# A change to a kernel

A Trainium2 kernel in raw Bass. Each change is traced through the code before it is run; then its result is given, and at the end why.

## The inputs

From the reference program:

~~~python
kernel_name = 'mk_xattn_ffn_d1_seqx_r4_693b3c'
~~~

The reference program's inputs, by name, type and shape:

~~~text
x: float32 [8, 512, 256]
ctx_1024: float32 [8, 512, 256]
L0_xattn_Wq: float32 [256, 256]
L0_xattn_Wkv: float32 [256, 512]
L0_xattn_Wout: float32 [256, 256]
L0_xattn_bout: float32 [256]
L0_ffn_q_node_w: float32 [15, 256]
L0_ffn_q_node_b: float32 [15]
L0_ffn_q_w1: float32 [16, 256, 64]
L0_ffn_q_b1: float32 [16, 64]
L0_ffn_q_w2: float32 [16, 64, 256]
L0_ffn_q_b2: float32 [16, 256]
L0_ffn_k_node_w: float32 [15, 256]
L0_ffn_k_node_b: float32 [15]
L0_ffn_k_w1: float32 [16, 256, 64]
L0_ffn_k_b1: float32 [16, 64]
L0_ffn_k_w2: float32 [16, 64, 256]
L0_ffn_k_b2: float32 [16, 256]
L0_ffn_v_node_w: float32 [15, 256]
L0_ffn_v_node_b: float32 [15]
L0_ffn_v_w1: float32 [16, 256, 64]
L0_ffn_v_b1: float32 [16, 64]
L0_ffn_v_w2: float32 [16, 64, 256]
L0_ffn_v_b2: float32 [16, 256]
~~~

## The kernel

This version passes the check below. Parts that the changes do not touch are left out, as marked.

~~~python
from contextlib import ExitStack
import concourse.bass as bass
from concourse import mybir
F32 = mybir.dt.float32
F32R = mybir.dt.float32r
BF16 = mybir.dt.bfloat16
ALU = mybir.AluOpType
ACT = mybir.ActivationFunctionType
AX = mybir.AxisListType
P = 128
B, N, D = 8, 512, 256
H = 16
DH = D // H
# ... lines 14 to 16 left out
KC = D // P
J = 2 * N
JT = J // P
LEAVES, LEAF_W, NODES = 16, 64, 15
BR = 3
HID = LEAVES * LEAF_W
HT = HID // P
PARTS = 3
PAIRS = ((0, 0), (0, 1), (1, 0), (1, 1), (0, 2), (2, 0))
SK = len(PAIRS) * DH
VW = DH + 1
BIG = 1e30
EPS = 1e-5
SCALE1 = float(DH) ** -0.5
SCALE2 = float(D) ** -0.5
UNITS = G * JT
STILES = H * T
LEAD = 28
S_PER_UNIT = (3, 2, 2, 2, 2, 2, 1, 1)
TAIL = STILES - G * sum(S_PER_UNIT)
STACK = 2 * len(PAIRS)
# ... lines 38 to 45 stand in the diff
def unit_tiles(u, more):
    return row_tiles(LEAD + sum(S_PER_UNIT) * (u // JT) + sum(S_PER_UNIT[:u % JT]), S_PER_UNIT[u % JT], more)
def tail_tile(part):
    return divmod(STILES + LEAD - TAIL + part, STILES)
def uses_d(more):
    keys = []
    for u in range(UNITS):
        keys += [("s",) + n for n in unit_tiles(u, more)]
        if u % JT == 1 and u > JT:
            keys += [("oT", u // JT - 1)]
        if more and u in FRONT_AT:
            keys += [FRONT_AT[u]]
    if not more:
        return keys + [("oT", G - 1), ("dT",), ("out", 0), ("out", 1)]
    s = [("s",) + tail_tile(n) for n in range(TAIL)]
    return keys + [("oT", G - 1)] + s[:2] + [("dT",)] + s[2:] + [("out", 0), ("out", 1)]
V_KEYS = [("v", n) for n in range(len(V_TILES))]
def uses_a(more):
    keys = []
    for u in range(UNITS):
        if u + 1 < UNITS or more:
            keys += [("e", (u + 1) % UNITS, h) for h in range(HG)]
        if u % JT == M_AT and (u // JT + 1 < G or more):
            keys += [("m", (u // JT + 1) % G)]
    return keys + (V_KEYS if more else [])
def chain_steps(where):
# ... lines 72 to 80 left out
    for u in range(UNITS):
        for n in unit_tiles(u, more):
            steps += mx(n)
        if u % JT == 1 and u > JT:
            steps += [("oT", u // JT - 1)]
        if more and u == STATS_AT:
# ... lines 87 to 95 left out
class Order:
    def __init__(self, before, batch, last):
        self.per, first = len(batch), len(before)
        self.number = {"before": {key: n for n, key in enumerate(before)},
                       "batch": {key: first + n for n, key in enumerate(batch)},
                       "last": {key: first + n for n, key in enumerate(last)}}
        for where, keys in (("before", before), ("batch", batch), ("last", last)):
# ... lines 103 to 105 left out
class Ring(Order):
# ... lines 107 to 112 left out
    def wait_free(self, engine, at, key, emptied, source=None):
        number = self.number[at[0]]
        if source is not None and number[source] > number[key] - self.slots:
# ... lines 116 to 120 left out
CHAIN = Order(*(chain_steps(where) for where in ("before", "batch", "last")))
# ... lines 122 to 137 left out
def program(nc, x, ctx, wq, wkv, wout, bout, ffn, c_ident, c_mask, c_path, c_flip, out):
    keep = ExitStack()
    with keep:
        def sem(name):
            return keep.enter_context(nc.semaphore(name))
        def sb(name, shape, dt=F32):
            return keep.enter_context(nc.sbuf_tensor(name, shape, dt))
        x1_dram = nc.dram_tensor("x1_dram", (B, N, D), F32, kind="Internal").ap()
# ... lines 146 to 153 left out
        nb = sb("nb", [96, 1])
        gates = sb("gates", [P, N], BF16)
        half = sb("half", [P, T])
        carrier_v = sb("carrier_v", [P, 1])
        st, mv = sb("st", [P, T, 6]), sb("mv", [P, T, 2])
        ve, rstd = sb("ve", [P, T]), sb("rstd", [P, T])
        work = sb("work", [P, 7 * T * D])
        x1n = work[:, 6144:7168].rearrange("p (t d) -> p t d", t=T)
        raw2 = [work[:, 2048 * n:2048 * (n + 1)] for n in (0, 1, 2, 0)]
        ps_d = keep.enter_context(nc.psum_tensor("ps_d", [P, 2, 1024], F32))
        ps_a = keep.enter_context(nc.psum_tensor("ps_a", [P, 3, 512], F32))
        ps_o = keep.enter_context(nc.psum_tensor("ps_o", [P, 512], F32))
        d_full, d_done = sem("d_full"), sem("d_done")
        a_full, a_done = sem("a_full"), sem("a_done")
        h_full, h_done = sem("h_full"), sem("h_done")
        f_full, f_done = sem("f_full"), sem("f_done")
        h_high, f_high = sem("h_high"), sem("f_high")
        x_loaded, ctx_loaded = sem("x_loaded"), sem("ctx_loaded")
        wq_loaded, wkv_loaded, wout_loaded = sem("wq_loaded"), sem("wkv_loaded"), sem("wout_loaded")
# ... lines 173 to 182 stand in the diff
        max_split, mrow_stacked = sem("max_split"), sem("mrow_stacked")
        masked, pv_done, pv_copied = sem("masked"), sem("pv_done"), sem("pv_copied")
# ... lines 185 to 190 stand in the diff
        var2, rstd2_done, yn_done, gates_done = sem("var2"), sem("rstd2_done"), sem("yn_done"), sem("gates_done")
        stored = sem("stored")
        def first_column(jt):
            return 0 if jt < T else P * (jt - T)
        def rows_of(array, b):
            return array[bass.ds(b, 1)].rearrange("o (t p) d -> p (o t) d", p=P)
        def tiles(t):
            return slice(P * t, P * (t + 1))
        def flat(array):
            return array.rearrange("p a b -> p (a b)")
        def both(array, *index):
            return tuple(array[(slice(None), part) + index] for part in (0, 1))
        def product(pe, dst, pairs, first=True, last=True):
            passes = [(w[i], m[j]) for w, m in pairs for i, j in ((1, 0), (0, 1), (0, 0))]
            for n, (w, m) in enumerate(passes):
                mm = pe.matmul(dst, w, m, start=first and n == 0, stop=last and n == len(passes) - 1)
            return mm
        def turn_rows(pe, dst, src):
            for k in range(KC):
# ... lines 210 to 222 left out
        def low_part(dve, low, src, high):
            return dve.tensor_tensor(low, src, high.bitcast(F32), ALU.subtract)
        def statistics(dve, src, var, signal, at, link, name="ln"):
            for t in range(T):
                last = dve.bn_stats(st[:, t, :], src[:, t, :])
            link(at, (name, 0), last)
            dve.memset(carrier_v[:, 0:1], 0.0)
            for t in range(T):
                last = dve.bn_aggr(mv[:, t, :], st[:, t, :])
            link(at, (name, 1), last)
            dve.tensor_scalar(var[:, :], mv[:, :, 1], EPS, None, ALU.add).then_inc(signal, 1)
        def normalise(dve, src, dst, signal):
            for t in range(T):
                last = dve.tensor_scalar(dst[:, t, :], src[:, t, :], mv[:, t, 0:1], rstd[:, t:t + 1],
                                         ALU.subtract, ALU.mult)
            last.then_inc(signal, 1)
        with ExitStack() as es:
# ... lines 240 to 242 left out
            x_in = work[:, 4608:5632].rearrange("p (t d) -> p t d", t=T)
            xn = work[:, 5632:6656].rearrange("p (t d) -> p t d", t=T)
            ctx_in = sb1("ctx_in", [P, T, D])
            res = sb1("res", [P, T, D])
            xnT = sb1("xnT", [P, 2, KC, N], F32R)
            cT = sb1("cT", [P, 2, KC, N], F32R)
            oT = cT
# ... lines 250 to 253 left out
            ks = sb1("ks", [P, H, J], BF16)
            v_sb = sb1("v_sb", [P, JT, H, VW])
# ... lines 256 to 262 left out
            bias = sb1("bias", [P, D])
# ... lines 264 to 273 left out
            o_flat = flat(o_sb[:, :, :])
# ... lines 275 to 288 left out
            def _(sp):
                def load(dst, src, signal):
                    sp.dma_start(dst, src).then_inc(signal, 16)
                load(x_in, rows_of(x, 0), x_loaded)
                load(identf[:, :], c_ident, ident_loaded)
                load(ctx_in[:, :, :], rows_of(ctx, 0), ctx_loaded)
                load(maskf, c_mask, const_loaded)
                load(path[:, :], c_path, const_loaded)
                load(flip[:, :], c_flip, const_loaded)
                load(bias[:, :], bout.partition_broadcast(P), const_loaded)
                sp.wait_ge(raw_zeroed, 2)
                for r in range(BR):
                    node_w, node_b, w1_d, b1_d, w2_d, b2_d = ffn[r]
                    for copy in range(2):
                        at = 32 * r + NODES * copy
                        load(noderaw[at:at + NODES, :], node_w, raw_loaded)
                        load(nb[at:at + NODES, :], node_b.rearrange("(n o) -> n o", o=1), raw_loaded)
                    load(b1raw[HT * r:HT * (r + 1), :], b1_d.rearrange("(t a) h -> t (a h)", a=2), raw_loaded)
                    for k in range(PARTS):
                        load(b2raw[LEAVES * k:LEAVES * (k + 1), r, :], b2_d, raw_loaded)
                def stack(g):
                    rows = slice(HG * DH * (g % 2), HG * DH * (g % 2 + 1))
                    heads = slice(HG * g, HG * (g + 1))
                    for n, (qp, kp) in enumerate(PAIRS):
                        terms = slice(DH * n, DH * (n + 1))
                        f = g // 2
                        load(qs[terms, heads, :], parts[rows, qp, 0, N * f:N * (f + 1)], stacked[g])
                        load(ks[terms, heads, :], parts[rows, kp, 1 + f, :], stacked[g])
                def max_rows(at, g):
                    sp.wait_ge(a_done, RING_A.count(at, ("m", g)))
                    for k in range(2):
                        load(qs[SK + k:SK + k + 1, HG * g:HG * (g + 1), :],
                             mrow[HG * k:HG * (k + 1), :], mrow_stacked)
# ... lines 322 to 327 stand in the diff
                sp.wait_ge(pool_setup, 3)
                for k in range(PARTS):
                    load(mk[SK + k:SK + k + 1, :, :], b1p[k], bias_rows)
                    load(b2s[LEAVES * k:LEAVES * (k + 1), :, :], b2p[k][LEAVES * k:LEAVES * (k + 1)], bias_rows)
                stack(1)
                sp.wait_ge(parts_done, 3)
                stack(2)
                max_rows(("before", 0), 0)
# ... lines 336 to 342 stand in the diff
                    load(ctx_in[:, :, :], rows_of(ctx, b + 1), ctx_loaded)
                    max_rows(at, 1)
                    max_rows(at, 2)
                    sp.wait_ge(parts_done, 3 * b + 5)
                    stack(0)
                    sp.wait_ge(pv_done, UNITS * b + 2 * JT)
                    stack(1)
                    max_rows(at, 3)
                    sp.wait_ge(pv_done, UNITS * b + 3 * JT)
                    stack(2)
                    max_rows(at, 0)
# ... lines 354 to 365 stand in the diff
                load_w1(sp, raw2[0], 1, raw2_loaded)
                load_w2(sp, raw2[1], 1, raw2_loaded)
                load_w1(sp, raw2[2], 2, raw2_loaded)
                store(at)
                sp.wait_ge(x1_stored, 16 * B)
            @block.gpsimd
            def _(pool):
                for n, (dst, value) in enumerate(((noderaw, 0.0), (nb[:, :], 0.0))):
                    pool.memset(dst, value).then_inc(raw_zeroed, 1)
# ... lines 375 to 381 stand in the diff
                        pool.wait_ge(var1, 1)
                        pool.tensor_tensor(rstd[:, :], ve[:, :], half[:, :], ALU.pow).then_inc(rstd1_done, 1)
                        pool.wait_ge(rstd1_done, 1)
# ... lines 385 to 396 stand in the diff
                        pool.wait_ge(a_done, RING_A.count(at, ("e", u, HG - 1)))
                        pool.tensor_tensor(carrier_p[:, u:u + 1], half[:, 0:1], half[:, 0:1], ALU.add)
                        c = first_column(u % JT)
                        tile = probs[:, u % 3, :, c:c + P]
                        pool.affine_select(tile, tile, [[0, HG], [1, P]], ALU.is_ge, 0.0, base=0,
                                           channel_multiplier=-1).then_inc(masked, 1)
                def third_part(b, n):
                    pool.wait_ge(part2_done, 3 * b + n + 1)
                    pool.tensor_tensor(parts[:, 2, n, :], rest[:, :], parts[:, 1, n, :],
# ... lines 406 to 423 stand in the diff
            @block.scalar
            def _(act):
                def high(at, key, dst, signal):
                    act.wait_ge(d_full, RING_D.count(at, key))
                    act.activation(dst, d_slot(at, key), ACT.Copy).then_inc(signal, 1)
                def weight_high(n):
                    raw, split, loaded = weights[n]
                    act.wait_ge(loaded, 32 if loaded is w1q_loaded else 16)
                    act.activation(flat(split[:, 0, :, :]), raw, ACT.Copy).then_inc(w_high, 1)
                def exps(at, u):
                    own, u, later = at, u % UNITS, u // UNITS
                    c = first_column(u % JT)
                    for h in range(HG):
                        act.wait_ge(a_full, RING_A.count(own, ("e", u, h)))
                        if h == 0 and (u >= 3 or later):
                            act.wait_ge(pv_done, UNITS * (at[1] + later) + (u - 2 if u >= 3 else -1))
                        act.activation(probs[:, u % 3, h, c:N], a_slot(own, ("e", u, h))[:, c:N], ACT.Exp,
                                       scale=SCALE1).then_inc(a_done, 1)
                def max_row(at, g, sent):
                    act.wait_ge(a_full, RING_A.count(at, ("m", g)))
                    if sent is not None:
                        act.wait_ge(mrow_stacked, 32 * sent)
                    act.activation(mrow[:, :], a_slot(at, ("m", g))[0:2 * HG, 0:N // 2].bitcast(BF16),
                                   ACT.Copy).then_inc(a_done, 1)
                def front(at, key):
                    if key == ("xT",):
                        high(at, key, flat(xnT[:, 0, :, :]), x_high)
                    elif key == ("cT",):
                        high(at, key, flat(cT[:, 0, :, :]), c_high)
                    else:
                        high(at, key, parts[:, 0, FRONT.index(key) - 2, :], part1_done)
                def values(at, n):
# ... lines 456 to 458 left out
                    act.activation(v_sb[:, first:first + count, :, 0:DH], src, ACT.Copy).then_inc(a_done, 1)
                def attention(at, more):
                    b = at[1]
                    for u in range(UNITS):
                        if u + 1 < UNITS or more:
                            exps(at, u + 1)
                        if u % JT == M_AT and (u // JT + 1 < G or more):
                            g = u // JT + 1
                            max_row(at, g % G, G * b + g)
                        if more and u in FRONT_AT:
                            front(at, FRONT_AT[u])
                        if u % JT == JT - 1:
                            g = u // JT
# ... lines 472 to 474 left out
                            act.activation(pv_sb[:, :], ps_o[:, :], ACT.Copy).then_inc(pv_copied, 1)
# ... lines 476 to 478 left out
                    high(at, ("dT",), flat(oT[:, 0, :, :]), heads_high)
# ... lines 480 to 487 left out
                weight_high(0)
                weight_high(1)
# ... lines 490 to 494 left out
                act.activation(node[:, 0, :, :].rearrange("p k n -> p (k n)"), ps_o[:, 0:KC * 96],
                               ACT.Copy).then_inc(node_high, 1)
                weight_high(2)
                weight_high(3)
                act.wait_ge(w_split, 4)
                load_w2(act, raw_ffn, 0, w2q_loaded)
                weight_high(4)
# ... lines 502 to 506 left out
                with act.Fori(0, B - 1) as b:
                    attention(("batch", b), True)
                attention(("last", B - 1), False)
            @block.vector
            def _(dve):
# ... lines 512 to 519 left out
                def weight_low(n):
                    raw, split, loaded = weights[n]
                    dve.wait_ge(w_high, n + 1)
                    low_part(dve, flat(split[:, 1, :, :]), raw, flat(split[:, 0, :, :])).then_inc(w_split, 1)
                def stats_1(at, b):
                    dve.wait_ge(x_loaded, 16 * (b + 1))
                    statistics(dve, x_in, ve, var1, at, link)
                def normalise_1(b):
                    dve.wait_ge(rstd1_done, b + 1)
                    normalise(dve, x_in, xn, xn_done)
                def row_max(at, tile):
# ... lines 531 to 535 left out
                    if n % (HG * T) == HG * T - 1:
# ... lines 537 to 539 left out
                        dve.tensor_tensor(mx2[:, g, :, 1, :], rowmax[:, g, :, :], mx2[:, g, :, 0, :],
                                          ALU.subtract).then_inc(max_split, 1)
                def normalise_heads(at, g):
                    s = take(at, ("oT", g))[:, 0:N].rearrange("p (t h c) -> p t h c", t=T, h=HG)
                    link(at, ("oT", g), dve.reciprocal(rinv[:, g, :, :], s[:, :, :, DH]))
                    dst = o_sb[:, :, HG * DH * g:HG * DH * (g + 1)].rearrange("p t (h c) -> p t h c", h=HG)
                    dve.tensor_tensor(dst, s[:, :, :, 0:DH],
                                      rinv[:, g, :, :].unsqueeze(3).broadcast_to([P, T, HG, DH]),
                                      ALU.mult).then_inc(d_done, 1)
                def low(at, key, split, signal, value):
                    s = take(at, key)
                    dve.wait_ge(signal, value)
                    low_part(dve, flat(split[:, 1, :, :]), s, flat(split[:, 0, :, :])).then_inc(d_done, 1)
                def front(at, key, b):
                    if key == ("xT",):
                        low(at, key, xnT, x_high, b + 1)
                    elif key == ("cT",):
                        low(at, key, cT, c_high, b + 1)
                    else:
                        s, n = take(at, key), FRONT.index(key) - 2
                        dve.wait_ge(part1_done, 3 * b + n + 1)
                        if n > 0:
                            dve.wait_ge(parts_done, 3 * b + n)
                        dve.tensor_tensor(rest[:, :], s, parts[:, 0, n, :], ALU.subtract).then_inc(d_done, 1)
                        done(at, key)
                        dve.tensor_copy(parts[:, 1, n, :], rest[:, :]).then_inc(part2_done, 1)
                def attention(at, more):
                    b = at[1]
                    for u in range(UNITS):
                        for tile in unit_tiles(u, more):
                            row_max(at, tile)
                        if u % JT == 1 and u > JT:
                            normalise_heads(at, u // JT - 1)
                        if more and u in FRONT_AT:
                            front(at, FRONT_AT[u], b + 1)
                        if more and u == STATS_AT:
                            stats_1(at, b + 1)
                        if more and u == NORM_AT:
                            normalise_1(b + 1)
                        if not more and u == 3 * JT + 1:
# ... lines 580 to 592 left out
                    dve.wait_ge(res_done, b + 1)
                    for c in range(2):
                        s = take(at, ("out", c)).rearrange("p (t d) -> p t d", d=D)[:, 0:2, :]
                        rows = res[:, 2 * c:2 * c + 2, :]
                        dve.tensor_tensor(rows, rows, s, ALU.add).then_inc(d_done, 1)
# ... lines 598 to 601 left out
                weight_low(0)
                weight_low(1)
# ... lines 604 to 610 left out
                low_part(dve, node[:, 1, :, :].rearrange("p k n -> p (k n)"), ps_o[:, 0:KC * 96],
                         node[:, 0, :, :].rearrange("p k n -> p (k n)")).then_inc(node_done, 1)
                weight_low(2)
                weight_low(3)
                dve.wait_ge(raw_loaded, 16 * BR * 8)
                for name, raw, rem, p3 in (("b2", b2raw, b2rem, b2p), ("b1", b1raw, b1rem, b1p)):
                    link(at0, (name, 0), dve.tensor_copy(p3[0], raw))
                    link(at0, (name, 1), dve.tensor_tensor(rem, raw, p3[0], ALU.subtract))
                    link(at0, (name, 2), dve.tensor_copy(p3[1], rem))
                    last = dve.tensor_tensor(p3[2], rem, p3[1], ALU.subtract)
                    if name == "b2":
                        link(at0, (name, 3), last)
                last.then_inc(bias_split, 1)
                for n in range(HG * T):
                    row_max(at0, (0, n))
                dve.tensor_scalar(mk[0:SK, :, :].rearrange("p t (a c) -> p (t a) c", a=2),
                                  path[:, :].unsqueeze(2).broadcast_to([SK, BR * LEAVES, LEAF_W]), BIG, None,
                                  ALU.mult).then_inc(dve_setup, 1)
                for k in range(PARTS):
                    last = dve.tensor_copy(ohm[0:SK, :, LEAVES * k:LEAVES * (k + 1)],
                                           path[:, :].rearrange("p (r l) -> p r l", r=BR))
                last.then_inc(dve_setup, 1)
                for n in range(HG * T, LEAD):
                    row_max(at0, (0, n))
                weight_low(4)
                with dve.Fori(0, B - 1) as b:
                    attention(("batch", b), True)
                attention(("last", B - 1), False)
            @block.tensor
            def _(pe):
# ... lines 641 to 646 left out
                def row_scores(at, tile):
# ... lines 648 to 652 left out
                    q = qs[0:SK, h, tiles(t)]
                    pe.matmul(s[:, 0:N], q, ks[0:SK, h, 0:N], start=True, stop=True)
                    c = N + P * t
                    pe.matmul(s[:, N:c + P], q, ks[0:SK, h, N:c + P], start=True, stop=False)
# ... lines 657 to 664 left out
                def key_scores(at, u, heads):
                    if u % JT == 0 and heads[0] == 0:
                        pe.wait_ge(mrow_stacked, 32 * (G * at[1] + u // JT + 1))
                    u = u % UNITS
                    g, jt = u // JT, u % JT
                    c = first_column(jt)
                    for h in heads:
                        s = open_a(at, ("e", u, h))
                        pe.matmul(s[:, c:N], ks[0:SK + 2, HG * g + h, tiles(jt)], qs[0:SK + 2, HG * g + h, c:N],
                                  start=True, stop=True).then_inc(a_full, 1)
                def weigh(at, u):
                    g, jt = u // JT, u % JT
                    c = first_column(jt)
                    b = at[1]
                    if jt == 0 and g > 0:
                        pe.wait_ge(pv_copied, G * b + g)
                    if u == 0:
                        pe.wait_ge(a_done, RING_A.per * b + len(RING_A.number["before"]))
                    elif jt < T:
                        pe.wait_ge(a_done, RING_A.count(at, ("e", u, HG - 1)))
                    else:
                        pe.wait_ge(masked, G * T * b + T * g + jt - T + 1)
                    for h in range(HG):
                        mm = pe.matmul(ps_o[32 * h:32 * h + VW, c:N], v_sb[:, jt, HG * g + h, :],
                                       probs[:, u % 3, h, c:N], start=(jt == 0), stop=(jt == JT - 1))
                    mm.then_inc(pv_done, 1)
# ... lines 691 to 696 left out
                def front(at, key, b):
                    if key == ("xT",):
                        pe.wait_ge(xn_done, b + 1)
                        mm = turn_rows(pe, open_d(at, key), xn)
                    elif key == ("cT",):
                        pe.wait_ge(ctx_loaded, 16 * (b + 1))
                        mm = turn_rows(pe, open_d(at, key), ctx_in)
                    elif key == ("q",):
                        if at[0] != "before":
                            pe.wait_ge(stacked[G - 1], 16 * STACK * b)
                        s = open_d(at, key, ("xT",))
                        for f in range(2):
                            mm = product(pe, s[:, N * f:N * (f + 1)],
                                         [(both(wq_sb, k, tiles(f)), both(xnT, k, slice(0, N))) for k in range(KC)])
                    else:
                        s, f = open_d(at, key, ("cT",)), key[1]
                        for c, src in enumerate((cT, xnT)):
                            mm = product(pe, s[:, N * c:N * (c + 1)],
                                         [(both(wkv_sb, k, tiles(f)), both(src, k, slice(0, N))) for k in range(KC)])
                    mm.then_inc(d_full, 1)
                def values(at, n):
                    s = open_a(at, ("v", n))
                    for i, tile in enumerate(V_TILES[n]):
                        src = (cT, xnT)[tile // T]
                        mm = product(pe, s[:, D * i:D * (i + 1)],
                                     [(both(src, k, tiles(tile % T)), both(wkv_sb, k, slice(D, 2 * D)))
                                      for k in range(KC)])
                    mm.then_inc(a_full, 1)
                def attention(at, more):
                    b = at[1]
# ... lines 727 to 732 stand in the diff
                                row_scores(at, tile)
                        if u % JT == M_AT and (u // JT + 1 < G or more):
                            g = u // JT + 1
# ... lines 736 to 742 stand in the diff
                        values(at, 0)
                        values(at, 1)
                    turn_heads(at, G - 1)
                    if more:
                        for n in range(2):
                            values(at, 2 + n)
                            row_scores(at, tail_tile(n))
                    turn_rows(pe, open_d(at, ("dT",), ("oT", G - 1)), o_sb).then_inc(d_full, 1)
                    if more:
                        for n in range(2, 4):
                            values(at, 2 + n)
                            row_scores(at, tail_tile(n))
                    for c in range(2):
                        s = open_d(at, ("out", c), ("dT",))
                        for k2 in range(2):
                            mm = product(pe, s[:, D * k2:D * (k2 + 1)],
                                         [(both(oT, k, tiles(2 * c + k2)), both(wout_sb, k, slice(0, D)))
                                          for k in range(KC)])
                        mm.then_inc(d_full, 1)
                at0 = ("before", 0)
                pe.wait_ge(ident_loaded, 16)
                front(at0, ("cT",), 0)
                front(at0, ("xT",), 0)
                pe.wait_ge(w_split, 1)
                front(at0, ("q",), 0)
                pe.wait_ge(w_split, 2)
                front(at0, ("k", 0), 0)
                front(at0, ("k", 1), 0)
                for n in range(len(V_TILES)):
                    values(at0, n)
                pe.wait_ge(raw_loaded, 16 * BR * 8)
                pe.wait_ge(dve_setup, 1)
# ... lines 775 to 786 stand in the diff
                    s = open_a(at0, ("e", 0, h))
                    pe.matmul(s, ks[0:SK + 2, h, tiles(0)], qs[0:SK + 2, h, :],
                              start=True, stop=True).then_inc(a_full, 1)
                pe.wait_ge(node_done, 1)
                pe.wait_ge(dve_setup, 5)
                pe.wait_ge(bias_rows, 16 * 2 * PARTS)
                with pe.Fori(0, B - 1) as b:
                    attention(("batch", b), True)
                attention(("last", B - 1), False)
        with ExitStack() as es:
            def sb2(name, shape, dt=F32):
                return es.enter_context(nc.sbuf_tensor(name, shape, dt))
            p2 = work[:, 0:2048].rearrange("p (t n) -> p t n", t=T)
            res = work[:, 2048:3072].rearrange("p (t d) -> p t d", t=T)
            w1 = [w1q] + [sb2(f"w1{r}", [P, 2, KC, HID], F32R) for r in "kv"]
            w2 = [w2q] + [sb2(f"w2{r}", [P, 2, HT, D], F32R) for r in "kv"]
            splits = [w1[1], w2[1], w1[2], w2[2]]
            yT = sb2("yT", [P, 2, KC, N], F32R)
            hidden = sb2("hidden", [P, 2, HT, N], F32R)
# ... lines 806 to 818 left out
            def _(sp):
                def load(dst, src, signal):
                    sp.dma_start(dst, src).then_inc(signal, 16)
                sp.wait_ge(w2_split, 1)
                load(raw2[3].rearrange("p (t d) -> p t d", t=HT),
                     ffn[2][4].rearrange("(t a) h d -> (a h) t d", a=2), last_loaded)
                def store(at):
                    sp.wait_ge(f_done, RING_F.count(at, ("y", 1)))
                    load(rows_of(out, at[1]), res, stored)
                sp.wait_ge(w2_split, 2)
                load(res, rows_of(x1_dram, 0), res_loaded)
                with sp.Fori(0, B - 1) as b:
                    sp.wait_ge(h_done, RING_H.per * b + len(RING_H.number["before"]))
                    load(x1n, rows_of(x1_dram, b + 1), x1_loaded)
                    store(("batch", b))
                    sp.wait_ge(stored, 16 * (b + 1))
                    load(res, rows_of(x1_dram, b + 1), res_loaded)
                store(("last", B - 1))
                sp.wait_ge(stored, 16 * B)
            @block.gpsimd
            def _(pool):
# ... lines 840 to 845 stand in the diff
            def _(act):
                def high(at, key, dst, func=ACT.Copy):
                    act.wait_ge(h_full, RING_H.count(at, key))
                    act.activation(dst, h_slot(at, key), func).then_inc(h_high, 1)
# ... lines 850 to 861 stand in the diff
                        for t in range(HT):
                            high(at, ("h", r, t), hidden[:, 0, t, :], ACT.Relu)
                        if r < 2:
                            branch_high(at, r, flat(qk2T[r][:, 0, :, :]))
                    if more:
                        for k in range(KC):
                            high(at, ("yT", k), yT[:, 0, k, :])
                    for t in range(T):
                        act.wait_ge(x_max, T * b + t + 1)
                        act.activation(p2[:, t, :], ps_o[:, :], ACT.Exp, bias=nmaxs[:, t:t + 1], scale=SCALE2,
                                       accum_out=sums[:, t:t + 1]).then_inc(x_done, 1)
# ... lines 873 to 883 stand in the diff
            @block.vector
            def _(dve):
                def link(at, key, ins):
                    ins.then_inc(chain2, 1)
                    dve.wait_ge(chain2, CHAIN2.count(at, key))
                def take(at, key):
                    dve.wait_ge(f_full, RING_F.count(at, key))
                    return f_slot(at, key)
                def low(at, key, dst, high):
                    dve.wait_ge(h_high, HIGH_H.count(at, key))
                    low_part(dve, dst, h_slot(at, key), high).then_inc(h_done, 1)
                def branch_low(at, r, split):
# ... lines 896 to 904 stand in the diff
                def normalise_2(b):
                    dve.wait_ge(rstd2_done, b + 1)
                    normalise(dve, x1n, x1n, yn_done)
                def decisions(at, b):
                    s = take(at, ("node",))[:, :]
                    dve.tensor_scalar(g0[:, :], s[0:96, 0:N], nb[:, 0:1], 0.0, ALU.add, ALU.is_ge).then_inc(f_done, 1)
                    dve.wait_ge(f_done, RING_F.count(at, ("node",)))
                    dve.tensor_scalar(gates[0:96, :], g0[:, :], flip[:, 0:1], None,
                                      ALU.not_equal).then_inc(gates_done, 1)
                def chosen_leaves(at):
                    for r in range(BR):
                        dve.wait_ge(h_full, RING_H.count(at, ("one", r)))
                        dve.tensor_scalar(onehot[:, r, :], h_slot(at, ("one", r))[0:48], 0.0, None,
                                          ALU.max).then_inc(h_done, 1)
                def feedforward(at, more):
                    b = at[1]
                    for r in range(BR):
                        for t in range(HT):
                            key = ("h", r, t)
                            dve.wait_ge(h_high, HIGH_H.count(at, key))
                            dve.scalar_tensor_tensor(out=hidden[:, 1, t, :], in0=h_slot(at, key), scalar=0.0,
                                                     in1=hidden[:, 0, t, :].bitcast(F32), op0=ALU.max,
                                                     op1=ALU.subtract).then_inc(h_done, 1)
# ... lines 928 to 939 left out
                        dve.tensor_scalar(nmaxs[:, t:t + 1], nmax[:, t:t + 1], SCALE2, None,
                                          ALU.mult).then_inc(x_max, 1)
                    branch_low(at, 2, v2)
                    for t in range(T):
                        if t == 2 and more:
                            decisions(at, b + 1)
                        low(at, ("pT", t), p2T[:, 1, t, :], p2T[:, 0, t, :])
                    dve.wait_ge(x_done, T * b + T)
                    link(at, ("sum",), dve.reciprocal(rs2[:, :], sums[:, :]))
                    dve.wait_ge(res_loaded, 16 * (b + 1))
                    for c in range(2):
                        s = take(at, ("y", c)).rearrange("p (t d) -> p t d", d=D)
                        for k in range(2):
                            t = 2 * c + k
                            last = dve.scalar_tensor_tensor(out=res[:, t, :], in0=s[:, k, :],
                                                            scalar=rs2[:, t:t + 1], in1=res[:, t, :],
                                                            op0=ALU.mult, op1=ALU.add)
                        last.then_inc(f_done, 1)
# ... lines 958 to 970 stand in the diff
            @block.tensor
            def _(pe):
                def open_f(at, key, source=None):
                    RING_F.wait_free(pe, at, key, f_done, source)
                    return f_slot(at, key)
                def open_h(at, key):
                    RING_H.wait_free(pe, at, key, h_done)
                    return h_slot(at, key)
                def turned(at, b):
                    pe.wait_ge(yn_done, b + 1)
                    for k in range(KC):
                        s = open_h(at, ("yT", k))
                        for t in range(T):
                            mm = pe.transpose(s[:, tiles(t)], x1n[:, t, tiles(k)], identf[:, :])
                        mm.then_inc(h_full, 1)
                def decide(at):
                    pe.wait_ge(h_done, RING_H.count(at, TURN_Y[-1]))
                    s = open_f(at, ("node",))
                    product(pe, s[0:96, 0:N], [(both(node, k, slice(0, 96)), both(yT, k, slice(0, N)))
                                               for k in range(KC)]).then_inc(f_full, 1)
                def choose_leaves(at, b):
                    pe.wait_ge(gates_done, b + 1)
                    for r in range(BR):
                        s = open_h(at, ("one", r))
                        pe.matmul(s[0:48, :], ohm[:, r, :], gates[:, :], start=True, stop=True).then_inc(h_full, 1)
                def hidden_layer(at, r):
                    for t in range(HT):
                        s = open_h(at, ("h", r, t))
                        product(pe, s, [(both(w1[r], k, tiles(t)), both(yT, k, slice(0, N))) for k in range(KC)],
                                last=False)
                        pe.matmul(s, mk[:, HT * r + t, :], gates[:, :], start=False, stop=True).then_inc(h_full, 1)
                def feedforward(at, more):
                    b = at[1]
                    for r in range(2):
                        if r > 0:
                            pe.wait_ge(w2_split, 2)
                        hidden_layer(at, r)
                        s = open_f(at, ("f", r))
                        for t in range(HT):
                            pe.wait_ge(h_done, RING_H.count(at, ("h", r, t)))
                            for k in range(KC):
                                product(pe, s[:, N * k:N * (k + 1)],
                                        [(both(w2[r], t, tiles(k)), both(hidden, t, slice(0, N)))],
                                        first=(t == 0), last=False)
# ... lines 1015 to 1018 left out
                    pe.wait_ge(w2_split, 4)
# ... lines 1020 to 1023 left out
                    for t in range(T):
# ... lines 1025 to 1032 left out
                        product(pe, s, [(both(hidden, j, tiles(t)), both(w2[2], j, slice(0, D))) for j in range(HT)],
                                last=False)
# ... lines 1035 to 1059 left out
                with pe.Fori(0, B - 1) as b:
                    feedforward(("batch", b), True)
                feedforward(("last", B - 1), False)
# ... lines 1063 to 1079 left out
def by_column(w):
    return w.reshape(D, G, HG, DH).transpose(0, 1, 3, 2).reshape(D, D)
def kernel(**inputs):
# ... lines 1083 to 1098 left out
    out = nc.dram_tensor("out_0_dram", (B, N, D), _mybir.dt.float32, kind="ExternalOutput").ap()
# ... lines 1100 to 1103 left out
~~~

## The check

Each version is built for the chip and then run in the instruction-level simulator with its race detector on. The run must end, and the outputs must be finite and agree with the reference within bounds. A version can fail by a data race, a semaphore race, a deadlock, NaN or inf, wrong values, a read of memory that it has not written, or a refusal by the build. The simulator fills memory that was never written with NaN and refuses most reads of bytes that still belong to an earlier tile. The race detector takes semaphore waits and drains, with what follows from them, as order. Queue order serves between TensorE's matmuls and transposes, except in the row-tile case below; on another engine it does not order a compute instruction's write after an earlier compute instruction's read, whatever the distance. It also counts as data races, when nothing orders them, two engines on one PSUM bank and 32-partition quadrant, reads included; two matmuls from different row tiles of one tiling mode into one bank and quadrant; and two Pool instructions in which different Q7 cores both read or both write the same 16 partitions, the cores being counted from each operand's start partition. A wait on an engine's compute instruction covers its earlier compute instructions. Most reads of SBUF or PSUM bytes last written under another tensor's name are refused, padding included.

## Change 1, to the kernel above

~~~diff
--- before.py
+++ after.py
@@ -38,8 +38,8 @@
 M_AT = 4
 FRONT = [("cT",), ("xT",), ("q",), ("k", 0), ("k", 1)]
 V_TILES = ((0, 1), (2, 3), (4,), (5,), (6,), (7,))
-FRONT_AT = {8: ("cT",), 9: ("xT",), 10: ("q",), 11: ("k", 0), 12: ("k", 1)}
-STATS_AT, NORM_AT = 5, 7
+FRONT_AT = {5: ("cT",), 6: ("xT",), 8: ("q",), 9: ("k", 0), 10: ("k", 1)}
+STATS_AT, NORM_AT = 2, 4
 def row_tiles(n, count, more):
     tiles = [divmod(m, STILES) for m in range(n, n + count)]
     return [(k, m) for k, m in tiles if k == 0 or more]
@@ -173,10 +173,12 @@
         w1q_loaded, w2q_loaded = sem("w1q_loaded"), sem("w2q_loaded")
         ident_loaded, const_loaded, raw_loaded = sem("ident_loaded"), sem("const_loaded"), sem("raw_loaded")
         raw_zeroed, pool_setup, dve_setup = sem("raw_zeroed"), sem("pool_setup"), sem("dve_setup")
+        ones_set = sem("ones_set")
         w_high, w_split = sem("w_high"), sem("w_split")
         bias_split, bias_rows = sem("bias_split"), sem("bias_rows")
         node_turned, node_high, node_done = sem("node_turned"), sem("node_high"), sem("node_done")
-        var1, rstd1_done, xn_done, res_done = sem("var1"), sem("rstd1_done"), sem("xn_done"), sem("res_done")
+        var1, rstd1_done, xn_done = sem("var1"), sem("rstd1_done"), sem("xn_done")
+        residual_loaded, res_done = sem("residual_loaded"), sem("res_done")
         c_high, x_high, heads_high = sem("c_high"), sem("x_high"), sem("heads_high")
         part1_done, part2_done, parts_done = sem("part1_done"), sem("part2_done"), sem("parts_done")
         stacked = [sem(f"stacked{g}") for g in range(G)]
@@ -185,6 +187,7 @@
         x1_stored = sem("x1_stored")
         chain, chain2 = sem("chain"), sem("chain2")
         raw2_loaded, w2_high, w2_split = sem("raw2_loaded"), sem("w2_high"), sem("w2_split")
+        w2_last_high = sem("w2_last_high")
         last_loaded = sem("last_loaded")
         x_full, x_max, x_done = sem("x_full"), sem("x_max"), sem("x_done")
         x1_loaded, res_loaded = sem("x1_loaded"), sem("res_loaded")
@@ -322,6 +325,9 @@
                 def store(at):
                     sp.wait_ge(d_done, RING_D.count(at, ("out", 1)))
                     load(rows_of(x1_dram, at[1]), res[:, :, :], x1_stored)
+                def load_residual(b):
+                    load(res[:, :, :], rows_of(x, b), residual_loaded)
+                load_residual(0)
                 sp.wait_ge(parts_done, 2)
                 stack(0)
                 sp.wait_ge(bias_split, 1)
@@ -336,7 +342,6 @@
                 stack(3)
                 with sp.Fori(0, B - 1) as b:
                     at = ("batch", b)
-                    sp.wait_ge(res_done, b + 1)
                     sp.wait_ge(xn_done, b + 1)
                     load(x_in, rows_of(x, b + 1), x_loaded)
                     sp.wait_ge(pv_done, UNITS * b + 1)
@@ -354,12 +359,13 @@
                     sp.wait_ge(pv_done, UNITS * b + 4 * JT)
                     stack(3)
                     store(at)
+                    sp.wait_ge(x1_stored, 16 * (b + 1))
+                    load_residual(b + 1)
                 at = ("last", B - 1)
                 for g in range(1, G):
                     max_rows(at, g)
                 for g in range(G):
                     sp.wait_ge(stacked[g], 16 * STACK * B)
-                sp.wait_ge(res_done, B)
                 sp.wait_ge(pv_done, UNITS * (B - 1) + 1)
                 sp.wait_ge(x1_stored, 16 * (B - 1))
                 load(x1n, rows_of(x1_dram, 0), x1_loaded)
@@ -375,7 +381,7 @@
                     pool.wait_ge(raw_zeroed, n + 1)
                 for n, (dst, value) in enumerate((
                         (half[:, :], -0.5), (mk[SK:P, :, :], 0.0), (ohm[SK:P, :, :], 0.0), (ohm[SK:SK + 1, :, :], 1.0),
-                        (gates[SK:P, :], 1.0), (ks[SK:SK + 2, :, :], 1.0), (v_sb[:, :, :, DH:VW], 1.0))):
+                        (gates[SK:P, :], 1.0), (v_sb[:, :, :, DH:VW], 1.0))):
                     pool.memset(dst, value).then_inc(pool_setup, 1)
                     pool.wait_ge(pool_setup, n + 1)
                     if n == 0:
@@ -385,12 +391,10 @@
                 def rstd_1(b):
                     pool.wait_ge(var1, b + 1)
                     pool.tensor_tensor(rstd[:, :], ve[:, :], half[:, :], ALU.pow).then_inc(rstd1_done, 1)
-                def residual(b, stores=None):
-                    if stores is not None:
-                        pool.wait_ge(x1_stored, stores)
-                    pool.wait_ge(x_loaded, 16 * (b + 1))
+                def residual(b):
+                    pool.wait_ge(residual_loaded, 16 * (b + 1))
                     for t in range(T):
-                        last = pool.tensor_tensor(res[:, t, :], x_in[:, t, :], bias[:, :], ALU.add)
+                        last = pool.tensor_tensor(res[:, t, :], res[:, t, :], bias[:, :], ALU.add)
                     last.then_inc(res_done, 1)
                 def causal(at, u):
                     if u % JT >= T:
@@ -406,18 +410,23 @@
                                        ALU.subtract).then_inc(parts_done, 1)
                 for n in range(3):
                     third_part(0, n)
+                pool.wait_ge(parts_done, 3)
+                pool.memset(ks[SK:SK + 2, :, :], 1.0).then_inc(ones_set, 1)
+                pool.wait_ge(ones_set, 1)
                 pool.wait_ge(const_loaded, 16 * 4)
-                residual(0)
                 with pool.Fori(0, B - 1) as b:
                     for u in range(UNITS):
                         causal(("batch", b), u)
                         if FRONT_AT.get(u - 1, ("",))[0] in ("q", "k"):
                             third_part(b + 1, FRONT.index(FRONT_AT[u - 1]) - 2)
-                        if u == STATS_AT + 1:
+                        if u == STATS_AT:
                             rstd_1(b + 1)
-                    residual(b + 1, stores=16 * (b + 1))
+                        if u == 2 * JT + 1:
+                            residual(b)
                 for u in range(UNITS):
                     causal(("last", B - 1), u)
+                    if u == 2 * JT + 1:
+                        residual(B - 1)
                     if u == UNITS - 1:
                         pool.wait_ge(var2, 1)
                         pool.tensor_tensor(rstd[:, :], ve[:, :], half[:, :], ALU.pow).then_inc(rstd2_done, 1)
@@ -727,6 +736,8 @@
                     for u in range(UNITS):
                         tiles_here = unit_tiles(u, more)
                         for k in range(2):
+                            if k == 1 and u - 1 in FRONT_AT:
+                                weigh(at, u)
                             if u + 1 < UNITS or more:
                                 key_scores(at, u + 1, (2 * k, 2 * k + 1))
                             for tile in tiles_here[:1] if k == 0 else tiles_here[1:]:
@@ -736,7 +747,8 @@
                             turn_max(at, g % G, G * b + g + 1)
                         if u % JT == 1 and u > JT:
                             turn_heads(at, u // JT - 1)
-                        weigh(at, u)
+                        if u - 1 not in FRONT_AT:
+                            weigh(at, u)
                         if more and u in FRONT_AT:
                             front(at, FRONT_AT[u], b + 1)
                     if more:
@@ -775,12 +787,13 @@
                 for k in range(KC):
                     mm = pe.transpose(ps_o[:, 96 * k:96 * (k + 1)], noderaw[:, tiles(k)], identf[0:96, 0:96])
                 mm.then_inc(node_turned, 1)
-                pe.wait_ge(pool_setup, 7)
+                pe.wait_ge(pool_setup, 6)
                 pe.wait_ge(dve_setup, 3)
                 for n in range(LEAD):
                     row_scores(at0, (0, n))
                     if n == HG * T + 1:
                         turn_max(at0, 0, 1)
+                pe.wait_ge(ones_set, 1)
                 pe.wait_ge(w_split, 5)
                 pe.wait_ge(mrow_stacked, 32)
                 for h in range(HG):
@@ -840,6 +853,15 @@
                 def rstd_2(b):
                     pool.wait_ge(var2, b + 1)
                     pool.tensor_tensor(rstd[:, :], ve[:, :], half[:, :], ALU.pow).then_inc(rstd2_done, 1)
+                for n in range(4):
+                    if n < 3:
+                        pool.wait_ge(w2_high, n + 1)
+                    else:
+                        pool.wait_ge(last_loaded, 16)
+                        pool.tensor_copy(flat(splits[n][:, 0, :, :]), raw2[n]).then_inc(w2_last_high, 1)
+                        pool.wait_ge(w2_last_high, 1)
+                    pool.tensor_tensor(flat(splits[n][:, 1, :, :]), raw2[n], flat(splits[n][:, 0, :, :]).bitcast(F32),
+                                       ALU.subtract).then_inc(w2_split, 1)
                 with pool.Fori(0, B - 1) as b:
                     rstd_2(b + 1)
             @block.scalar
@@ -850,12 +872,6 @@
                 def branch_high(at, r, dst):
                     act.wait_ge(f_full, RING_F.count(at, ("f", r)))
                     act.activation(dst, f_slot(at, ("f", r)), ACT.Copy).then_inc(f_high, 1)
-                def weight_high(n):
-                    if n < 3:
-                        act.wait_ge(raw2_loaded, 16 * 5)
-                    else:
-                        act.wait_ge(last_loaded, 16)
-                    act.activation(flat(splits[n][:, 0, :, :]), raw2[n], ACT.Copy).then_inc(w2_high, 1)
                 def feedforward(at, more):
                     b = at[1]
                     for r in range(BR):
@@ -873,11 +889,11 @@
                     branch_high(at, 2, flat(v2[:, 0, :, :]))
                     for t in range(T):
                         high(at, ("pT", t), p2T[:, 0, t, :])
-                weight_high(0)
                 for k in range(KC):
                     high(("before", 0), ("yT", k), yT[:, 0, k, :])
-                for n in range(1, 4):
-                    weight_high(n)
+                act.wait_ge(raw2_loaded, 16 * 5)
+                for n in range(3):
+                    act.activation(flat(splits[n][:, 0, :, :]), raw2[n], ACT.Copy).then_inc(w2_high, 1)
                 with act.Fori(0, B - 1) as b:
                     feedforward(("batch", b), True)
                 feedforward(("last", B - 1), False)
@@ -896,9 +912,6 @@
                     dve.wait_ge(f_high, BR * at[1] + r + 1)
                     low_part(dve, flat(split[:, 1, :, :]), f_slot(at, ("f", r)),
                              flat(split[:, 0, :, :])).then_inc(f_done, 1)
-                def weight_low(n):
-                    dve.wait_ge(w2_high, n + 1)
-                    low_part(dve, flat(splits[n][:, 1, :, :]), raw2[n], flat(splits[n][:, 0, :, :])).then_inc(w2_split, 1)
                 def stats_2(at, b):
                     dve.wait_ge(x1_loaded, 16 * (b + 1))
                     statistics(dve, x1n, ve, var2, at, link)
@@ -958,13 +971,10 @@
                         if c == 0 and more:
                             chosen_leaves(at)
                 at0 = ("before", 0)
-                weight_low(0)
                 for k in range(KC):
                     low(at0, ("yT", k), yT[:, 1, k, :], yT[:, 0, k, :])
                 decisions(at0, 0)
                 chosen_leaves(at0)
-                for n in range(1, 4):
-                    weight_low(n)
                 with dve.Fori(0, B - 1) as b:
                     feedforward(("batch", b), True)
                 feedforward(("last", B - 1), False)
~~~

### Trace

1. Hunks in order.
 - `FRONT_AT` moves to 5, 6, 8, 9, 10; `STATS_AT, NORM_AT` to 2, 4.
 - New semaphores: `ones_set`, `residual_loaded`, `w2_last_high`.
 - SP: `load_residual`, filling `res` from `x`. Two `res_done` waits go. `x1_stored` plus `load_residual(b + 1)` are added at the end of a batch.
 - Pool: the `ks` ones leave `pool_setup` and move after `third_part`. `rstd_1` runs at u=2. `residual` works in place at u=17.
 - PE: `weigh` moves before heads 2, 3 for u=6, 7, 9, 10, 11. It waits `pool_setup` 6 and `ones_set` 1.
 - Phase 2: Pool takes all four low parts and the fourth high part. ACT keeps three high parts, and DVE drops `weight_low`.

2. Ring order for D. `uses_d` lists s tiles, then oT, then front. Unit 9 now has both `("oT", 0)` and `("k", 0)`. PE runs row scores, `turn_heads`, then `front`; DVE runs `row_max`, `normalise_heads`, `front`. All three agree. The chain adds its statistics steps after oT at u=2, where no oT exists; lines 87 to 95 are partly unseen.

3. x_in and xn. SP waits `xn_done` b+1 before `load(x_in, ...)`. Can Pool still be reading `x_in`? `residual` now reads `res` and no longer `x_in`, so DVE is the only reader. Its statistics precede its normalise, and `xn_done` covers both. DVE waits `x_loaded` 16(b+2) at u=2. SP reaches that load after `store` of the previous batch, which needs only DVE's finished out adds, so no cycle arises. DVE then raises `var1`. Pool at u=2 has no causal work, since `u % JT >= T` begins at 4 with T=4, so `rstd_1` runs and u=4 proceeds. The write of `xn` at u=4 overwrites data that PE turned for the previous xT; DVE took that `d_full` earlier. `ve`, `mv` and `st` are rewritten after link waits on later DVE instructions, or after `rstd1_done`.

4. cT at u=5. PE waits `ctx_loaded` 16(b+2). SP issues it after `pv_done` 32b+1, which unit 0 gives. `cT` also serves as `oT`: ACT writes it only after the new `d_full`, which PE raised after its earlier out products and values. The overwrite is ordered.

5. q, k at 8, 9, 10. Is `parts` still being read by the stack DMAs? PE waits `stacked[G - 1]` for 16·STACK·(b+1) before q; that stack was issued at the end of the previous iteration or before the loop. Group 2 rows (tiles 32 to 47) begin at u=1, tile 28+4, so the lower groups' scores are already consumed by u=8; the waits inside `row_scores` are left out, but those scores use the stacked data. `rest` at q: PE waited `masked` for u=4 to 7, and Pool raised those after the older `third_part`, so the write follows.
 stack(0) for the next batch: SP waits `max_rows(at, 2)`, with m(2) at u=12, and `parts_done` 3b+5. Key scores of group 0 end at unit 6. Safe. stack(2) needs k1: Pool makes it at u=11, before `causal(12)`, and `pv_done` 32b+24 passes through later masks. It holds.

6. Cycle through `parts_done`? DVE for k0 waits for Pool's first part, made at u=9. That waits `part2_done` from DVE at u=8, which waits `part1_done` from ACT at unit 8 after `exps(9)`. PE issued key scores 9 before front q. k1 repeats one unit later. Nothing waits forward.

7. `weigh` moved. At u=9 PE issues e(10) heads 0, 1, then waits `a_done` for e(9,3). ACT runs exps(9) in its unit 8, needing only scores already issued and `pv_done` 32b+7, which is weigh(6). At u=6, 7 the wait is `masked`, from Pool after exps. The `jt == 0` weigh at u=8 is not moved (7 is not in `FRONT_AT`), so `pv_copied` keeps its place. `turn_heads` at u=9 reads the copied `pv_sb`, not `ps_o`. Each unit calls `weigh` exactly once, also in the last batch.

8. Residual. Loads: one before the loop, seven inside, eight in all; Pool waits 16(b+1) in batch b and 16·8 in the last. `load_residual(b + 1)` follows `x1_stored` 16(b+1), so the store's read has finished, and only one DMA is in flight per semaphore. DVE waits `res_done` b+1 before adding. `bias` is ready by `const_loaded` 64. The in-place add touches a different t each time.

9. Final loads of phase 1. `raw2[2]` is columns 4096 to 6144, over `x_in` and part of `xn`. `pv_done` 32·7+1 follows PE's last turn of `xn`, which waited `xn_done`. With Pool's read gone, dropping `res_done` B leaves no reader.

10. Ones. `pool_setup` now has half, mk, ohm, ohm, gates, v_sb: six, and PE waits 6. SP's 3 still covers mk and ohm. `ks[96:98]` is read only by key scores; PE waits `ones_set` before the first. Row scores stop at `0:SK`, and stacks write below 96. Pool's `parts_done` 3 needs no ones. Any unseen wait on `pool_setup` 7 cannot be judged.

11. Phase 2 weights. ACT raises `w2_high` 1 to 3 after `raw2_loaded` 80; Pool subtracts after each, shapes 2048 by 2048. SP's `w2_split` 1 allows `raw2[3]`, 2 allows `res` over columns 2048 to 3072. Pool waits `last_loaded`, copies, waits `w2_last_high`, subtracts. All operands are SBUF, so Pool may touch them. The copy rounds by its float32r output type as the ACT copy did; the Trainium skill does not say how Pool rounds float32r, so some doubt stays.

12. `p2` covers columns 0 to 2048, the same bytes as `raw2[3]`. ACT formerly read them itself; does Pool's read now race ACT's first `Exp`? ACT waits `x_max`, raised by DVE after the scores. PE waits `w2_split` 4 before its t loop. The score lines fall in the left-out parts around it, and ACT's and DVE's order places them after the third hidden layer, whose `w1[2]` needs that split. The PE wait then orders Pool's read before the write. PE's `w2_split` 2 before branch 1 covers `w1[1]` and `w2[1]`.

13. Removed phase-2 DVE waits on `w2_high` guarded the reads in its own `weight_low`, which are gone too. Pool's later `rstd_2` still waits `var2`, and its split work needs nothing from the batch loop.

14. No fault found. The riskiest new access is Pool's read of `raw2[3]` beside ACT's write of `p2`, closed by `pe.wait_ge(w2_split, 4)`; next is Pool's float32r copy. The forecast is a pass.

Verdict before the run: it passes the check (chance of passing: 84 in 100).

### Result

The version passed the check.

## Why change 1 passed

A near version failed with a data race:

~~~text
RaceCondition: Serialization hazard (Pool instruction with Q7 core 6 writing SBUF partitions 96-111 then Pool instruction with Q7 core 0 writing SBUF partitions 96-111): the earlier instruction is Pool instruction #17 and engine Pool is only synchronized with Pool instructions through #16 when the current instruction issues; two Q7 cores both reading, or both writing, the same 16 SBUF partitions at the same time can corrupt data and hang the Pool engine (seen on trn2 hardware). Make the Pool engine wait for the earlier instruction's completion before it issues the current one.
Earlier instruction:
[cut]
~~~

From that version to this one:

~~~diff
--- before.py
+++ after.py
@@ -411,4 +411,5 @@
                 for n in range(3):
                     third_part(0, n)
+                pool.wait_ge(parts_done, 3)
                 pool.memset(ks[SK:SK + 2, :, :], 1.0).then_inc(ones_set, 1)
                 pool.wait_ge(ones_set, 1)
~~~

The place most easily broken is Pool's moved memset of the ones. `third_part(0, 2)` writes `parts[:, 2, n, :]` from partition 0, so core 6 writes partitions 96-111. `ks[SK:SK + 2, :, :]` starts at `SK` = 96, and by the check's rule cores are counted from the operand's start, so core 0 writes there. The tensors differ; the partitions meet.

The message gives the rule: two Q7 cores both writing the same 16 partitions need a wait on the earlier Pool instruction's completion. The Trainium skill's GPSIMD page agrees that consecutive Pool instructions are no barrier between cores.

`pool.wait_ge(parts_done, 3)` supplies that wait. The near version lacks only this line and reports core 6, then core 0, on 96-111. The instruction listing is cut, but the pair is the last third part and the memset: only the third parts raise `parts_done`, and the wait for its third increment alone removes the report. "through #16" fits: DVE's `dve.wait_ge(parts_done, 3 * b + n)` before `part2_done` already orders the first two parts, leaving the third open.

In the kernel before the change, the ones memset stood in the setup loop, where `pool.wait_ge(pool_setup, n + 1)` followed each memset. After the move, `pool.wait_ge(ones_set, 1)` keeps the later side closed.

The trace in hindsight. The forecast was right, but the trace missed the riskiest place. Step 10 checked readers and counts for the ones and never counted Q7 cores; it did not use the added `pool.wait_ge(parts_done, 3)` as the closing line. Step 14 ranked "Pool's read of `raw2[3]`" riskiest; the near run points to the memset at partition 96.

Step 10, "SP's 3 still covers mk and ohm", is false in part: 3 covers `half`, `mk` and the first `ohm` memset; the row of ones in `ohm` is the fourth. Step 12 is also inexact where it says that `w1[2]` needs the split behind `w2_split` 4: `w1[2]` is `splits[2]` and is complete at 3, and the fourth increment is for `w2[2]`.

Steps 2, 5, 10 and 12 leaned on left-out lines (chain steps, `row_scores` waits, an unseen `pool_setup` wait, the score lines). The pass settles those and step 11's float32r copy doubt for the simulator only; a chip was not run.

To carry over. When a Pool write is moved next to another Pool write, count the Q7 cores from each operand's start partition, even when the tensors differ, and find the wait on the earlier instruction's completion.
